# Full attention, then two windowed-attention and gated feed-forward layers, one core

A Trainium2 kernel in raw Bass, and a series of changes to it. Each change is traced through the code, then its result is given.

The kernel projects each token tile to queries, keys and values, runs full attention over 2048 keys for 32 head-batch pairs, and then applies two layers of windowed attention and gated feed-forward. Each engine walks its own instruction stream, and semaphores order the accesses to shared SBUF and PSUM buffers. In `attention_phase` TensorE writes `scores` into three PSUM banks, ScalarE exponentiates them into the `probs` ring, and TensorE's `weigh` accumulates the ring's tiles into the one-bank `pv`, which ScalarE copies to `o_stage` once per head. The row maxima of later heads are scored into `aux` ahead of use, taken by VectorE, split by GpSimd, and brought back as extra rows of `q_stack`. A hardware loop covers three heads a turn, and each waiting engine lowers its semaphores by the turn's rises.

## The inputs

The reference program's inputs, by name, type and shape:

~~~text
L0_attn_x: float32 [2, 2048, 256]
L0_attn_Wq: float32 [256, 256]
L0_attn_bq: float32 [256]
L0_attn_Wk: float32 [256, 256]
L0_attn_bk: float32 [256]
L0_attn_Wv: float32 [256, 256]
L0_attn_bv: float32 [256]
L0_attn_Wo: float32 [256, 256]
L0_attn_bo: float32 [256]
L0_ffn_wqkv: float32 [2, 256, 1536]
L0_ffn_q_scale: float32 [2, 64]
L0_ffn_k_scale: float32 [2, 64]
L0_ffn_wo: float32 [2, 512, 256]
L0_ffn_ln_g: float32 [2, 256]
L0_ffn_ln_b: float32 [2, 256]
L0_ffn_w1: float32 [2, 256, 1364]
L0_ffn_b1: float32 [2, 1364]
L0_ffn_w2: float32 [2, 682, 256]
L0_ffn_b2: float32 [2, 256]
~~~

## The kernel

This version passes the check below. Parts that the changes do not touch are left out, as marked.

~~~python
from contextlib import ExitStack
import concourse.bass as bass
import numpy as np
from concourse import mybir
F32 = mybir.dt.float32
BF16 = mybir.dt.bfloat16
F32R = mybir.dt.float32r
ACT = mybir.ActivationFunctionType
ALU = mybir.AluOpType
AX = mybir.AxisListType
P = 128
B, T, C = 2, 2048, 256
NT = B * T // P
TB = T // P
H1, D1 = 16, 16
NH = B * H1
NC = C // P
EPS = 1e-5
def identities(nc, block, ident, identb, made):
    @block.gpsimd
    def _(pool):
        nc.gpsimd.memset(ident[:], 0.0).then_inc(made, 1)
        pool.wait_ge(made, 1)
        nc.gpsimd.affine_select(out=ident[:], in_=ident[:], compare_op=ALU.not_equal, fill=1.0,
                                base=0, pattern=[[-1, P]], channel_multiplier=1).then_inc(made, 1)
        pool.wait_ge(made, 2)
        nc.gpsimd.tensor_copy(identb[:], ident[:]).then_inc(made, 1)
UNROLL = 4
class Step:
    def __init__(self, t, skipped, turn, tiles):
        self.t, self.skipped, self.turn = t, skipped, turn
        self.tiles = tiles
    def exists(self, d):
        return 0 <= self.t + self.skipped + d < self.tiles
    def layer(self, d):
        return (self.t + self.skipped + d) // NT
    def first(self, d):
        return self.turn is None and (self.t + self.skipped + d) % NT < 2
    def position(self, d):
        v = (self.t + self.skipped + d) % NT // 2
        return v if self.turn is None else v + UNROLL // 2 * self.turn
    def tile(self, d):
        return (self.t + self.skipped + d) % 2 * TB + self.position(d)
    def slot(self, d, n=4):
        return (self.t + d) % n
class Waiter:
    def __init__(self, eng):
        self.eng, self.sems, self.fallen = eng, {}, {}
    def on(self, sem, per_step, when=lambda step: True):
        self.sems[sem.name] = (sem, per_step, when)
        self.fallen[sem.name] = 0
        return sem
    def upto(self, sem, count):
        self.eng.wait_ge(sem, count - self.fallen[sem.name])
    def fall(self, steps):
        for sem, per_step, when in self.sems.values():
            rises = per_step * sum(when(step) for step in steps)
            if rises:
                self.eng.sem_inc(sem, -rises)
                self.fallen[sem.name] += rises
# ... lines 61 to 75 left out
GROUP = 4
QKV_LEAD = 4
def project_phase(nc, ins, x_sb, V1, qk_dram, ident, identb):
    with ExitStack() as ctx:
        sb = lambda n, s, d=F32: ctx.enter_context(nc.sbuf_tensor(n, s, d))
        ps = lambda n, s, d=F32: ctx.enter_context(nc.psum_tensor(n, s, d))
        sem = nc.alloc_semaphore
        HD = D1 // 2
# ... lines 84 to 118 left out
        STORES = 8
        CHUNKS = (slice(0, 1), slice(1, 4), slice(4, TB), slice(TB, NT))
        FIRST_OF_CHUNK = {chunk.start: c for c, chunk in enumerate(CHUNKS)}
# ... lines 122 to 127 left out
        def _(sp):
# ... lines 129 to 131 left out
            for g in range(NT // GROUP):
                b, tokens = g * GROUP // TB, slice(g * GROUP % TB * P, (g * GROUP % TB + GROUP) * P)
                sp.wait_ge(qkT_split, GROUP * (g + 1))
                for part, tile in enumerate((hiT, loT)):
                    for c in range(4):
                        heads = slice(b * H1 + c % 2 * (H1 // 2), b * H1 + (c % 2 + 1) * (H1 // 2))
                        rows = qk_dram[c // 2, part, heads].rearrange("h d t -> (h d) t")
                        sp.dma_start(rows[:, tokens], tile[:, g % 2, c].bitcast(F32)).then_inc(stored[g % 2], 16)
# ... lines 140 to 142 left out
        def _(dve):
            for t in steps:
# ... lines 145 to 154 left out
                    dve.wait_ge(w_rounded, 2)
                    nc.vector.tensor_tensor(w_lo[:], w_sb[:], w_hi[:], ALU.subtract)
                    nc.vector.tensor_tensor(bias_lo[:], bias_sb[:], bias_hi[:], ALU.subtract).then_inc(w_split, 1)
                if exists(t + 1):
                    s = (t + 1) % 2
                    dve.wait_ge(xT_rounded, t + 2)
                    nc.vector.tensor_tensor(xT_lo[:, s], psT[:, s, 0:C], xT_hi[:, s], ALU.subtract).then_inc(xT_split, 1)
                if exists(t + 4):
                    dve.wait_ge(stats_made, t + 5)
                    nc.vector.bn_aggr(mv[:, (t + 4) % 4, :], stats[:, (t + 4) % 4, :]).then_inc(mv_made, 1)
                if exists(t):
                    s = t % 2
                    if t == 0:
                        dve.wait_ge(cos_loaded, 16)
                    dve.wait_ge(qk_copied, t + 1)
                    if t >= 2:
                        dve.wait_ge(rot_done, t - 1)
                    nc.vector.tensor_tensor(qk_cos[:, s].rearrange("p (h d) -> p h d", d=HD), psQK[:, s].rearrange("p (h d) -> p h d", d=HD),
                                            cos_sb[:, t % TB, :].unsqueeze(1).to_broadcast([P, 4 * H1, HD]), ALU.mult).then_inc(cos_done, 1)
                if exists(t - 1):
                    s = (t - 1) % 2
                    dve.wait_ge(sin_done, t)
                    dve.wait_ge(cos_done, t)
                    nc.vector.tensor_tensor(qk_rot[:, s], qk_cos[:, s], qk_sin[:, s], ALU.add).then_inc(rot_done, 1)
                if exists(t - 2):
                    v = t - 2
                    g, at = v // GROUP, v % GROUP
                    dve.wait_ge(qkT_rounded, v + 1)
                    if g >= 2 and at == 0:
                        dve.wait_ge(stored[g % 2], 16 * STORES * (g // 2))
                    nc.vector.tensor_tensor(loT[:, g % 2, :, at * P:(at + 1) * P], psR[:, v % 2].rearrange("p (c t) -> p c t", c=4),
                                            hiT[:, g % 2, :, at * P:(at + 1) * P], ALU.subtract).then_inc(qkT_split, 1)
        @block.gpsimd
        def _(pool):
# ... lines 189 to 191 left out
            for t in steps:
# ... lines 193 to 198 left out
                if exists(t):
# ... lines 200 to 203 left out
                    o = qk_sin[:, t % 2].rearrange("p (h s d) -> p h s d", s=2, d=HD)
                    for half in range(2):
                        sn = sin_sb[:, t % TB, half, :].unsqueeze(1).to_broadcast([P, 2 * H1, HD])
                        last = nc.gpsimd.tensor_tensor(out=o[:, :, half], in0=v[:, :, 1 - half], in1=sn, op=ALU.mult)
                    last.then_inc(sin_done, 1)
        @block.tensor
        def _(pe):
            pe.wait_ge(ident_made, 3)
            pe.wait_ge(ones_made, 1)
            for t in steps:
                if exists(t + 1):
                    pe.wait_ge(xn_made, t + 2)
                    for k in range(NC):
                        last = nc.tensor.transpose(psT[:, (t + 1) % 2, k * P:(k + 1) * P], xn[:, (t + 1) % 4, k * P:(k + 1) * P], ident[:])
                    last.then_inc(xT_in_psum, 1)
                if exists(t):
# ... lines 220 to 226 left out
                    for out, columns, done in ((psQK[:, s], slice(0, 2 * C), None), (psV[:, s, 0:C], slice(2 * C, 3 * C), proj_done)):
                        for n, part in enumerate((bias_hi, bias_lo)):
                            nc.tensor.matmul(out, ones_row[0:1, :], part[0:1, columns], start=(n == 0), stop=False)
                        for k in range(NC):
                            for n, (x_part, w_part) in enumerate(((xT_hi, w_hi), (xT_hi, w_lo), (xT_lo, w_hi))):
                                last = nc.tensor.matmul(out, x_part[:, s, k * P:(k + 1) * P], w_part[:, k, columns],
                                                        start=False, stop=(k == NC - 1 and n == 2))
                    last.then_inc(proj_done, 1)
                if exists(t - 2):
                    v = t - 2
                    pe.wait_ge(rot_done, v + 1)
                    if v >= 2:
                        pe.wait_ge(qkT_split, v - 1)
                    for c in range(4):
                        last = nc.tensor.transpose(psR[:, v % 2, c * P:(c + 1) * P], qk_rot[:, v % 2, c * P:(c + 1) * P], ident[:])
                    last.then_inc(qkT_in_psum, 1)
        @block.scalar
        def _(act):
# ... lines 245 to 248 left out
            for t in steps:
                if exists(t + 1):
                    s = (t + 1) % 2
                    act.wait_ge(xT_in_psum, t + 2)
                    nc.scalar.copy(xT_hi[:, s], psT[:, s, 0:C]).then_inc(xT_rounded, 1)
                if exists(t + 2):
                    s = (t + 2) % 4
                    act.wait_ge(nmr_made, t + 3)
                    nc.scalar.activation(xn[:, s], x_sb[:, t + 2, :], ACT.Identity, bias=nmr[:, s:s + 1], scale=rstd[:, s:s + 1]).then_inc(xn_made, 1)
                if t == -2:
                    act.wait_ge(weights_loaded, 16)
                    nc.scalar.copy(w_hi[:], w_sb[:]).then_inc(w_rounded, 1)
                    act.wait_ge(bias_loaded, 16)
                    nc.scalar.copy(bias_hi[:], bias_sb[:]).then_inc(w_rounded, 1)
                if exists(t):
                    b, s = t // TB, t % 2
                    act.wait_ge(proj_done, t + 1)
                    if t >= 2:
                        act.wait_ge(sin_done, t - 1)
                    nc.scalar.copy(qk[:, s], psQK[:, s]).then_inc(qk_copied, 1)
                    nc.scalar.copy(V1[:, b * H1:(b + 1) * H1, t % TB, :], psV[:, s, 0:C].rearrange("p (h d) -> p h d", h=H1)).then_inc(v_copied, 1)
                if exists(t - 2):
                    v = t - 2
                    g, at = v // GROUP, v % GROUP
                    act.wait_ge(qkT_in_psum, v + 1)
                    if g >= 2 and at == 0:
                        act.wait_ge(stored[g % 2], 16 * STORES * (g // 2))
                    nc.scalar.copy(hiT[:, g % 2, :, at * P:(at + 1) * P], psR[:, v % 2].rearrange("p (c t) -> p c t", c=4)).then_inc(qkT_rounded, 1)
SPLIT_ROWS = 3 * D1
SCORE_ROWS = SPLIT_ROWS + 2
SECOND = P // 2
BLOCKS = T // 512
BANKS1 = 3
UNITS = 2
PROBS = 8
BODY = 3
VW = 32
LEAD = 5
AHEAD = BLOCKS * (TB + LEAD) - 1
LOADS = 6
ROWS_STEP, OUT_STEP = TB - 3, 3
def mask_and_shift(nc, pool, mask_sb, shift_sb):
    mask_made, shift_made = nc.alloc_semaphore("mask_made"), nc.alloc_semaphore("shift_made")
    nc.gpsimd.memset(shift_sb[:], 0.0).then_inc(shift_made, 1)
    pool.wait_ge(shift_made, 1)
    nc.gpsimd.affine_select(out=shift_sb[:, 0], in_=shift_sb[:, 0], compare_op=ALU.not_equal, fill=1.0,
                            base=1, pattern=[[-1, P]], channel_multiplier=1)
    nc.gpsimd.affine_select(out=shift_sb[:, 1], in_=shift_sb[:, 1], compare_op=ALU.not_equal, fill=1.0,
                            base=-(P - 1), pattern=[[-1, P]], channel_multiplier=1)
    nc.gpsimd.memset(mask_sb[:], 0.0).then_inc(mask_made, 1)
    pool.wait_ge(mask_made, 1)
    nc.gpsimd.affine_select(out=mask_sb[:, :, 0:P], in_=mask_sb[:, :, 0:P], compare_op=ALU.is_ge, fill=NO_KEY,
                            base=0, pattern=[[0, 2], [1, P]], channel_multiplier=-1)
    nc.gpsimd.affine_select(out=mask_sb[:, :, P:], in_=mask_sb[:, :, P:], compare_op=ALU.is_ge, fill=NO_KEY,
                            base=0, pattern=[[0, 2], [-1, P]], channel_multiplier=1)
def attention_phase(nc, qk_dram, rows_dram, QO, V1, mask_sb, shift_sb, ident):
    with ExitStack() as ctx:
        sb = lambda n, s, d=F32: ctx.enter_context(nc.sbuf_tensor(n, s, d))
        ps = lambda n, s, d=F32: ctx.enter_context(nc.psum_tensor(n, s, d))
        sem = nc.alloc_semaphore
        q_stack = sb("q_stack", [P, BODY, T], F32R)
        k_stack = sb("k_stack", [P, BODY, T], F32R)
        v_ones = sb("v_ones", [P, BODY, TB, VW])
        probs = sb("probs", [P, PROBS, 512])
        mx = sb("mx", [P, BODY, TB, 2])
        head_max = sb("head_max", [P, BODY, TB])
        m_parts = sb("m_parts", [P, P])
        m_rows = sb("m_rows", [2 * TB, P], F32R)
        o_stage = sb("o_stage", [P, 512])
        rsum = sb("rsum", [P, BODY, TB])
        scores = ps("scores", [P, BANKS1, 512])
        aux = ps("aux", [P, UNITS, 2, 512])
        pv = ps("pv", [P, 512])
        consts_made, minus_ones_made, pool_step = sem("consts_made"), sem("minus_ones_made"), sem("pool_step")
        for_max_loaded, for_scores_loaded, rows_loaded = ([sem(f"{name}_loaded{slot}") for slot in range(BODY)] for name in ("for_max", "for_scores", "rows"))
        head_begun, rows_copied, rows_freed, rows_stored = (sem(n) for n in ("head_begun", "rows_copied", "rows_freed", "rows_stored"))
        scores_ready, probs_ready = sem("scores_ready"), sem("probs_ready")
        pv_done, pv_copied, v_made = sem("pv_done"), sem("pv_copied"), sem("v_made")
        max_in_psum, max_taken, maxima_taken, maxima_written = sem("max_in_psum"), sem("max_taken"), sem("maxima_taken"), sem("maxima_written")
        m_parts_made, rows_in_psum = sem("m_parts_made"), sem("rows_in_psum")
        rsum_made = sem("rsum_made")
        block = ctx.enter_context(nc.Block())
        def steps():
            return [(0, s) for s in range(LEAD, TB)] + [(1, s) for s in range(LEAD)]
        def max_item(d, s, j):
            a, local = divmod(BLOCKS * s + j + AHEAD, BLOCKS * TB)
            return d + a, local // BLOCKS, local % BLOCKS
        def aux_items(left):
            items = []
            for d, s in steps():
                for j in (0, 2):
                    a, tile, q = max_item(d, s, j)
                    if left >= a:
                        items.append((d, s, j, "max", (a, tile, q // 2)))
                if (d, s) == (0, ROWS_STEP) and left >= 1:
                    items.append((d, s, 3, "rows", 1))
                if (d, s) == (1, OUT_STEP):
                    items.append((d, s, 3, "out", 0))
            return items
        FIRST_ROWS = TB * 2 + 4
        PROLOGUE_ITEMS = (AHEAD + BLOCKS * LEAD) // 2 + 1
        assert len(aux_items(2)) % UNITS == 0 and PROLOGUE_ITEMS % UNITS == 0
        DVE_ITEMS = len(aux_items(2)) - 1
        def first_unit(left):
            return len(aux_items(1)) % UNITS if left == 0 else 0
        def all_heads(eng, head, per_head, per_slot=()):
            with eng.Fori(0, (NH - 2) // BODY) as m:
                for r in range(BODY):
                    head(r, m * BODY + r, 2)
                for semaphore, rises in per_head:
                    eng.sem_inc(semaphore, -BODY * rises)
                for semaphores, rises in per_slot:
                    for semaphore in semaphores:
# ... lines 362 to 365 left out
        def _(sp):
            def load(slot, n, row0, loaded):
                for stack, what, parts in ((q_stack, 0, (0, 1, 0)), (k_stack, 1, (0, 0, 1))):
                    for i, part in enumerate(parts):
                        sp.dma_start(stack[row0 + i * D1:row0 + (i + 1) * D1, slot, :].bitcast(F32), qk_dram[what, part, n]).then_inc(loaded[slot], 16)
            def load_rows(r, slot, n):
                sp.wait_ge(rows_copied, r + 1)
                sp.dma_start(rows_dram[n].rearrange("a (t c) -> (a t) c", c=P), m_rows[:].bitcast(F32)).then_inc(rows_stored, 16)
                sp.wait_ge(rows_stored, 16 * (r + 1))
                sp.dma_start(q_stack[SPLIT_ROWS:SCORE_ROWS, slot, :].bitcast(F32), rows_dram[n]).then_inc(rows_loaded[slot], 16)
            def head(r, n, left):
                if left > 0:
                    sp.wait_ge(head_begun, r + 1)
                    load((r + 1) % BODY, n + 1, 0, for_scores_loaded)
                if left > 1:
                    load((r + 2) % BODY, n + 2, SECOND, for_max_loaded)
                if left > 0:
                    load_rows(r + 1, (r + 1) % BODY, n + 1)
# ... lines 384 to 390 left out
        def _(pool):
            nc.gpsimd.memset(k_stack[SECOND // 2:SECOND].bitcast(F32), -1.0).then_inc(minus_ones_made, 1)
            pool.wait_ge(minus_ones_made, 1)
            nc.gpsimd.memset(m_parts[:], 0.0).then_inc(consts_made, 1)
            nc.gpsimd.memset(v_ones[:], 0.0).then_inc(consts_made, 1)
            pool.wait_ge(consts_made, 2)
            nc.gpsimd.memset(v_ones[:, :, :, D1:D1 + 1], 1.0)
            def chain(instruction):
                instruction.then_inc(pool_step, 1)
                pool.wait_ge(pool_step, 1)
                pool.sem_inc(pool_step, -1)
            def split_max_and_v(r, slot, n):
                pool.wait_ge(maxima_taken, r + 1)
                chain(nc.gpsimd.tensor_copy(m_parts[:, 0:TB].bitcast(F32R), head_max[:, slot]))
                nc.gpsimd.tensor_tensor(out=m_parts[:, TB:2 * TB], in0=head_max[:, slot], in1=m_parts[:, 0:TB], op=ALU.subtract).then_inc(m_parts_made, 1)
                nc.gpsimd.tensor_copy(v_ones[:, slot, :, 0:D1], V1[:, n]).then_inc(v_made, 1)
            def head(r, n, left):
                if left > 0:
                    split_max_and_v(r + 1, (r + 1) % BODY, n + 1)
            split_max_and_v(0, 0, 0)
            all_heads(pool, head, ((maxima_taken, 1),))
            mask_and_shift(nc, pool, mask_sb, shift_sb)
        @block.tensor
        def _(pe):
            ring = dict(item=0, dve=0, act=0, last=[])
            def ring_unit():
                if len(ring["last"]) == UNITS:
                    pe.wait_ge(*ring["last"].pop(0))
                ring["item"] += 1
                return (ring["item"] - 1) % UNITS
            def for_dve():
                ring["dve"] += 1
                ring["last"].append((max_taken, ring["dve"]))
            def score_for_max(r, tile, block_of_keys, begun=None):
                if (tile, block_of_keys) == (0, 0):
                    pe.wait_ge(for_max_loaded[r % BODY], 16 * LOADS * (r // BODY + 1))
                if block_of_keys % 2 == 0:
                    ring["unit"] = ring_unit()
                rows = slice(SECOND, SECOND + SPLIT_ROWS)
                last = nc.tensor.matmul(aux[:, ring["unit"], block_of_keys % 2], q_stack[rows, r % BODY, tile * P:(tile + 1) * P],
                                        k_stack[rows, r % BODY, block_of_keys * 512:(block_of_keys + 1) * 512], start=True, stop=True)
                if block_of_keys % 2 == 1:
                    last.then_inc(max_in_psum, 1)
                    for_dve()
                elif begun is not None:
                    last.then_inc(begun, 1)
            def maximum_rows(r):
                pe.wait_ge(m_parts_made, r + 1)
                unit = ring_unit()
                nc.tensor.transpose(aux[:, unit, 0, 0:P], m_parts[:], ident[:]).then_inc(rows_in_psum, 1)
                ring["act"] += 1
                ring["last"].append((rows_freed, ring["act"]))
            def score(r, s, j):
                item = BLOCKS * (TB * r + s) + j
                if item >= BANKS1:
                    pe.wait_ge(probs_ready, item - BANKS1 + 1)
                if (s, j) == (0, 0):
                    pe.wait_ge(for_scores_loaded[r % BODY], 16 * LOADS * (r // BODY + 1))
                    pe.wait_ge(rows_loaded[r % BODY], 16 * (r // BODY + 1))
                nc.tensor.matmul(scores[:, item % BANKS1], k_stack[0:SCORE_ROWS, r % BODY, s * P:(s + 1) * P],
                                 q_stack[0:SCORE_ROWS, r % BODY, j * 512:(j + 1) * 512], start=True, stop=True).then_inc(scores_ready, 1)
            def weigh(r, s):
                if s == 0:
                    pe.wait_ge(v_made, r + 1)
                    if r:
                        pe.wait_ge(pv_copied, r)
                pe.wait_ge(probs_ready, BLOCKS * (TB * r + s + 1))
                for j in range(BLOCKS):
                    last = nc.tensor.matmul(pv[VW * j:VW * (j + 1), :], v_ones[:, r % BODY, s, :], probs[:, (BLOCKS * s + j) % PROBS],
                                            start=(s == 0), stop=(s == TB - 1), tile_position=(0, VW * j))
                last.then_inc(pv_done, 1)
            def output_item(r):
                pe.wait_ge(pv_copied, r + 1)
                unit = ring_unit()
                for c in range(4):
                    last = nc.tensor.transpose(aux[:, unit, 0, c * P:(c + 1) * P], o_stage[:, c * P:(c + 1) * P], ident[:])
                last.then_inc(max_in_psum, 1)
                for_dve()
            def step(r, d, s, left, first=False):
                for j in range(BLOCKS):
                    if left >= d:
                        score(r + d, s, j)
                    a, tile, block_of_keys = max_item(d, s, j)
                    if left >= a:
                        score_for_max(r + a, tile, block_of_keys, head_begun if (d, s, j) == (0, LEAD, 1) else None)
                    if j == 2 and s == 0 and not first:
                        weigh(r + d - 1, TB - 1)
                    elif j == 2 and s and left >= d:
                        weigh(r + d, s - 1)
                    if j == 2 and (d, s) == (0, ROWS_STEP) and left >= 1:
                        maximum_rows(r + 1)
                    if j == 2 and (d, s) == (1, OUT_STEP) and not first:
                        output_item(r)
            def head(r, n, left):
                if r == 0:
                    ring.update(start, last=list(start["last"]))
                for d, s in steps():
                    step(r, d, s, left)
            for m in range(AHEAD):
                score_for_max(m // (BLOCKS * TB), m // BLOCKS % TB, m % BLOCKS)
                if m == 2 * FIRST_ROWS - 1:
                    maximum_rows(0)
            for s in range(LEAD):
                step(-1, 1, s, 2, first=True)
            assert ring["item"] == PROLOGUE_ITEMS + 1
            start = dict(ring, last=list(ring["last"]))
            all_heads(pe, head, ((m_parts_made, 1), (v_made, 1), (pv_copied, 1), (probs_ready, BLOCKS * TB), (max_taken, DVE_ITEMS), (rows_freed, 1)),
                      ((for_max_loaded, 16 * LOADS), (for_scores_loaded, 16 * LOADS), (rows_loaded, 16)))
        @block.scalar
        def _(act):
            def copy_rows(r, unit):
                act.wait_ge(rows_in_psum, r + 1)
                nc.scalar.copy(m_rows[:], aux[0:2 * TB, unit, 0, 0:P]).then_inc(rows_copied, 1)
                act.drain().then_inc(rows_freed, 1)
            def exponentiate(r, s, j):
                item = BLOCKS * (TB * r + s) + j
                act.wait_ge(scores_ready, item + 1)
                if j == 0 and TB * r + s >= 2:
                    act.wait_ge(pv_done, TB * r + s - 1)
                nc.scalar.activation(probs[:, item % PROBS], scores[:, item % BANKS1], ACT.Exp, scale=float(D1) ** -0.5).then_inc(probs_ready, 1)
            def head(r, n, left):
                for d, s in steps():
                    if (d, s) == (1, 1):
                        act.wait_ge(pv_done, TB * (r + 1))
                        nc.scalar.copy(o_stage[:], pv[:]).then_inc(pv_copied, 1)
                    for j in range(BLOCKS):
                        if (d, s, j) == (0, ROWS_STEP, 3) and left >= 1:
                            place = [what[3] for what in aux_items(left)].index("rows")
                            copy_rows(r + 1, (first_unit(left) + place) % UNITS)
                        if left >= d:
                            exponentiate(r + d, s, j)
            copy_rows(0, FIRST_ROWS % UNITS)
            for s in range(LEAD):
                for j in range(BLOCKS):
                    exponentiate(0, s, j)
            all_heads(act, head, ((rows_in_psum, 1), (scores_ready, BLOCKS * TB), (pv_done, TB)))
        @block.vector
        def _(dve):
            taken = [0]
            def next_item():
                taken[0] += 1
                dve.wait_ge(max_in_psum, taken[0])
            def take_max(slot, tile, half, unit):
                next_item()
                nc.vector.reduce_max(mx[:, slot, tile, half:half + 1], aux[:, unit].rearrange("p a k -> p (a k)"), AX.X).then_inc(max_taken, 1)
                if (tile, half) == (TB - 1, 1):
                    dve.drain().then_inc(maxima_written, 1)
                    dve.wait_ge(maxima_written, 1)
                    dve.sem_inc(maxima_written, -1)
                    nc.vector.tensor_tensor(head_max[:, slot], mx[:, slot, :, 0], mx[:, slot, :, 1], ALU.max).then_inc(maxima_taken, 1)
            def write_output(r, n, unit):
                next_item()
                item = aux[:, unit, 0].rearrange("p (c j d) -> p c j d", c=4, j=4)
                nc.vector.reciprocal(rsum[:, r].rearrange("p (c j) -> p c j", c=4), item[:, :, :, D1]).then_inc(rsum_made, 1)
                dve.wait_ge(rsum_made, 1)
                dve.sem_inc(rsum_made, -1)
                nc.vector.tensor_tensor(QO[:, n].rearrange("p (j c) d -> p c j d", j=4), item[:, :, :, 0:D1],
                                        rsum[:, r].rearrange("p (c j) -> p c j", c=4).unsqueeze(3).to_broadcast([P, 4, 4, D1]),
                                        ALU.mult).then_inc(max_taken, 1)
            def head(r, n, left):
                if r == 0:
                    taken[0] = start
                for at, (d, s, j, kind, what) in enumerate(aux_items(left)):
                    unit = (first_unit(left) + at) % UNITS
                    if kind == "max":
                        take_max((r + what[0]) % BODY, what[1], what[2], unit)
                    if kind == "out":
                        write_output(r, n, unit)
            units = [("max", u) for u in range((AHEAD + BLOCKS * LEAD) // 2)]
            units.insert(FIRST_ROWS, ("rows", 0))
            for at, (kind, u) in enumerate(units):
# ... lines 562 to 565 left out
OUT_SEGMENTS = ((-2, 7, 0), (5, UNROLL, 6), (29, 8, 0))
def output_phase(nc, ins, x_sb, QO, ident, x1_dram, load_weights):
    with ExitStack() as ctx:
        sb = lambda n, s, d=F32: ctx.enter_context(nc.sbuf_tensor(n, s, d))
        ps = lambda n, s, d=F32: ctx.enter_context(nc.psum_tensor(n, s, d))
# ... lines 571 to 589 left out
        STORES = (0, 6, 11, 14, TB)
# ... lines 591 to 593 left out
        def _(sp):
            sp.dma_start(w_sb[:], ins["wo1"].rearrange("(k p) n -> p k n", p=P)).then_inc(weights_loaded, 16)
            sp.dma_start(bias_sb[:], ins["bo1"].partition_broadcast(P)).then_inc(weights_loaded, 16)
            load_weights(sp)
            for start, end in zip(STORES, STORES[1:]):
                sp.wait_ge(x1_normed, B * end)
                sp.dma_start(x1_out[:, :, start:end], x1_sb[:, :, start:end]).then_inc(x1_stored, 16)
            sp.wait_ge(x1_stored, 16 * (len(STORES) - 1))
# ... lines 602 to 635 left out
        def _(act):
            w = Waiter(act)
            w.on(oT_in_psum, 1), w.on(nmr_made[0], 1), w.on(nmr_made[1], 1)
            def normalise(dst, src, j, s, made):
                nc.scalar.activation(dst, src, ACT.Identity, bias=nmr[:, j, s:s + 1], scale=rstd[:, j, s:s + 1]).then_inc(made, 1)
            for st in walk(w, OUT_SEGMENTS, NT):
                if st.exists(1):
                    w.upto(oT_in_psum, st.t + 2)
                    nc.scalar.copy(oT[:, st.slot(1)], psT[:, st.slot(1), 0:C]).then_inc(oT_copied, 1)
                if st.exists(2):
                    b = (st.t + 2) % 2
# ... lines 647 to 651 left out
                if st.exists(-5):
                    w.upto(nmr_made[1], st.t - 4)
                    normalise(x_sb[:, st.tile(-5), :], x1_sb[:, (st.t - 5) % 2, st.position(-5), :], 1, st.slot(-5), x1_normed)
        @block.vector
        def _(dve):
# ... lines 657 to 659 left out
            def minus_mean_rstd(j, v, s):
                w.upto(rstd_made[j], v + 1)
                nc.vector.scalar_tensor_tensor(nmr[:, j, s:s + 1], mv[:, j, s, 0:1], -1.0, rstd[:, j, s:s + 1], ALU.mult, ALU.mult).then_inc(nmr_made[j], 1)
            def statistics(j, v, s, src):
                nc.vector.bn_stats(stats[:, j, s, :], src).then_inc(stats_made[j], 1)
            def mean_and_variance(j, v, s):
                w.upto(stats_made[j], v + 1)
                nc.vector.bn_aggr(mv[:, j, s, :], stats[:, j, s, :]).then_inc(mv_made[j], 1)
            for st in walk(w, OUT_SEGMENTS, NT):
# ... lines 669 to 672 left out
                if st.exists(-3):
                    w.upto(y_normed_made, t - 2)
                    x1_tile = x1_sb[:, (t - 3) % 2, st.position(-3), :]
                    nc.vector.tensor_tensor(x1_tile, y_normed[:, st.slot(-3)], x_sb[:, st.tile(-3), :], ALU.add).then_inc(x1_written, 1)
# ... lines 677 to 686 left out
LAYERS = 2
SPLIT_STEPS = (-2, -1)
H2, D2 = 8, 64
INNER = H2 * D2
HID = 682
HW = HID // P
HR = P // 2
HC = HW + 1
assert HID % P <= HR
W1_CHUNKS = 2 * HW + 1
NO_KEY = -1e30
PAIRS = ((0, 2), (4, 6), (1, 3), (5, 7))
PLACE = {h: (j, u) for j, pair in enumerate(PAIRS) for u, h in enumerate(pair)}
BANKS = 8
ITEMS = ([("xT", 2, "act", 0), ("qT", 1, "act", 1), ("kT", 1, "act", 2), ("shift", -1, "dve", 3)]
# ... lines 702 to 706 left out
TILE_OF = {name: d for name, d, _, _ in ITEMS}
READY_FOR = {name: r for name, _, r, _ in ITEMS}
BANK_OF = {name: b for name, _, _, b in ITEMS}
FREES = {"act": ["qT", "kT", "PT0", "PT2", "hT", "oT", "v"],
         "dve": ["xT", "PT1", "PT3", "shift", "q", "k", "H0", "H1", "H2", "S0", "S1", "Y", "S2", "S3", "F"]}
FREED_BY = {name: r for r, names in FREES.items() for name in names}
SEGMENTS = ((-2, 5, 0), (3, UNROLL, 6), (27, 8, 0), (35, UNROLL, 6), (59, 8, 0))
def last_layer(d):
    return lambda step: step.exists(d) and step.layer(d) == LAYERS - 1
def nth_last(step, d):
    before = sum((turns - 1) * steps for first, steps, turns in SEGMENTS if turns and first < NT)
    return step.t + before + d - (LAYERS - 1) * NT
# ... lines 719 to 736 left out
class Weights:
    def __init__(self, nc, ctx):
        sb = lambda n, s, d=F32: ctx.enter_context(nc.sbuf_tensor(n, s, d))
# ... lines 740 to 755 left out
    def x1_places(self, free_space):
        places, at = [], 0
        spaces = [t[:, 0].rearrange("p k n -> p (k n)") for t in (self.w1, self.w2, self.wo)] + [free_space]
        for space, loaded in zip(spaces, self.x1_loaded):
            n = min(space.shape[1] // C, NT - at)
            places.append((slice(at, at + n), space[:, 0:n * C].rearrange("p (t c) -> p t c", c=C), loaded))
            at += n
        assert at == NT
        return places
    def load(self, sp, ins):
        def rows_last(name, l):
            return ins[name][l].rearrange("(k p) n -> p k n", p=P)
# ... lines 768 to 778 left out
def feed_forward_phase(nc, weights, x_sb, free_space, x1_dram, x1_places, mask_sb, shift_sb, ident, identb):
    with ExitStack() as ctx:
        sb = lambda n, s, d=F32: ctx.enter_context(nc.sbuf_tensor(n, s, d))
# ... lines 782 to 785 left out
        def buffers_in(space):
            used = [0]
            def take(*shape):
                n = int(np.prod(shape))
                view = space[:, used[0]:used[0] + n]
                used[0] += n
                assert used[0] <= space.shape[1]
                names = "abcd"[:len(shape)]
                return view.rearrange(f"p ({' '.join(names)}) -> p {' '.join(names)}", **dict(zip(names, shape)))
            return take
# ... lines 796 to 819 left out
        PT = after_split[1](4, 2, 2, P)
# ... lines 821 to 835 left out
        ps = [ctx.enter_context(nc.psum_tensor(f"bank{b}", [P, 512], F32)) for b in range(BANKS)]
# ... lines 837 to 854 left out
        def _(sp):
            sp.wait_ge(first_layer_done, 1)
            for tiles, place, loaded in x1_places[:-1]:
                sp.dma_start(place, x1_dram[:, tiles]).then_inc(loaded, 16)
        @block.gpsimd
        def _(pool):
# ... lines 861 to 869 left out
            for st in walk(w, SEGMENTS, LAYERS * NT):
                t = st.t
                if st.exists(-1):
# ... lines 873 to 876 left out
                    nc.gpsimd.tensor_tensor(out=x_sb[:, st.tile(-1), :], in0=x_mid[:, st.slot(-1)], in1=b2_sb[:, st.layer(-1)], op=ALU.add).then_inc(x_b2_made, 1)
# ... lines 878 to 883 left out
                if st.exists(3):
                    nc.gpsimd.tensor_copy(x_stage[:, st.slot(3, 2)], x_sb[:, st.tile(3), :]).then_inc(x_staged, 1)
# ... lines 886 to 897 left out
        def _(pe):
# ... lines 899 to 903 left out
            def read(name, v):
                w.upto(freed_sem[FREED_BY[name]], freed[name, v])
            def begin(name, v):
                before = last_in_bank.get(BANK_OF[name])
                if before:
                    read(*before)
                last_in_bank[BANK_OF[name]] = (name, v)
                return bank(name)
            def end(instruction, name):
                instruction.then_inc(ready_sem[READY_FOR[name]], 1)
            for st in walk(w, SEGMENTS, LAYERS * NT):
# ... lines 915 to 945 left out
                if st.exists(2):
# ... lines 947 to 949 left out
                    L = st.layer(2)
# ... lines 951 to 1013 left out
        def _(act):
# ... lines 1015 to 1019 left out
            def item(name, v):
                w.upto(for_act, ready[name, v])
                return bank(name)
            def round_wqkv(layer):
                act.wait_ge(loaded_pe[layer], 16 * 4)
                for a in range(3):
                    columns = slice(a * INNER, (a + 1) * INNER)
                    nc.scalar.copy(wqkv_hi[:, layer, :, columns], wqkv_sb[:, layer, :, columns]).then_inc(wqkv_rounded, 1)
            for st in walk(w, SEGMENTS, LAYERS * NT):
                t = st.t
                if t == SPLIT_STEPS[0] and st.turn is None:
                    round_wqkv(0)
                if st.exists(2):
# ... lines 1033 to 1036 left out
                    nc.scalar.copy(carry_hi[:, st.slot(2)], src[:, C - 1:C])
                    nc.scalar.copy(xT_hi[:, s, P + 1:], src[:, P:C - 1]).then_inc(xT_rounded, 1)
                if st.exists(1):
                    src = item("qT", t + 1)
                    nc.scalar.copy(qT[:].rearrange("p c t -> p (c t)"), src[:]).then_inc(by_act, 1)
                    src = item("kT", t + 1)
                    nc.scalar.copy(kT[:, st.slot(1)].rearrange("p c t -> p (c t)"), src[:]).then_inc(by_act, 1)
                if st.exists(0):
                    for j in (0, 2):
                        src = item(f"PT{j}", t).rearrange("p (u b q) -> p u b q", u=2, b=2)
                        b0 = 1 if st.first(0) else 0
                        nc.scalar.copy(PT[:, j, :, b0:], src[:, :, b0:]).then_inc(by_act, 1)
                if st.exists(2):
                    for a, name in enumerate(("q", "k")):
# ... lines 1051 to 1058 left out
                if st.exists(0):
                    src = item("oT", t)
                    nc.scalar.copy(oT[:].rearrange("p c t -> p (c t)"), src[:]).then_inc(by_act, 1)
                if st.exists(2):
                    src = item("v", t + 2)
                    nc.scalar.copy(v_sb[:, st.slot(2)], src[:]).then_inc(by_act, 1)
                if t == SPLIT_STEPS[1] and st.turn is None:
                    round_wqkv(1)
                if last_layer(-3)(st):
                    w.upto(fnmr_made, nth_last(st, -3) + 1)
                    x_tile = x_sb[:, st.tile(-3), :]
# ... lines 1070 to 1091 left out
        def _(dve):
# ... lines 1093 to 1102 left out
            def item(name, v):
                if READY_FOR[name] == "dve":
                    w.upto(for_dve, ready[name, v])
                return bank(name)
            def split_wqkv(layer):
                for a in range(3):
                    dve.wait_ge(wqkv_rounded, 3 * layer + a + 1)
                    columns = slice(a * INNER, (a + 1) * INNER)
                    nc.vector.tensor_tensor(wqkv_lo[:, layer, :, columns], wqkv_sb[:, layer, :, columns],
                                            wqkv_hi[:, layer, :, columns], ALU.subtract).then_inc(wqkv_split, 1)
            def hidden(st, j):
                t = st.t
                w.upto(gate_made, 3 * (t - 1) + j + 1)
                for i in range(2):
                    chunk = 2 * j + i
                    rows, column = (slice(0, P), chunk) if chunk < HW else (slice(0, HR), 2 * HW)
                    last = nc.vector.scalar_tensor_tensor(act_T[rows, chunk], bank(f"H{j}")[rows, i * P:(i + 1) * P],
                                                          b1_dve[rows, st.layer(-1), column:column + 1], gate[rows, chunk], ALU.add, ALU.mult)
                last.then_inc(by_dve, 1)
            for st in walk(w, SEGMENTS, LAYERS * NT):
# ... lines 1123 to 1140 left out
                if last_layer(-2)(st):
# ... lines 1142 to 1144 left out
                    nc.vector.bn_stats(fstats[:, st.slot(-2)], x_sb[:, st.tile(-2), :]).then_inc(fstats_made, 1)
# ... lines 1146 to 1181 left out
                for j in range(4):
                    if st.exists(1):
                        src = item(f"S{j}", t + 1).rearrange("p (u k) -> p u k", u=2)
                        nc.vector.tensor_reduce(negmax[:, j], src[:, :, P if st.first(1) else 0:], AX.X, ALU.max, negate=True).then_inc(max_made, 1)
                    if j == 1 and st.exists(2):
                        w.upto(rot_made, t + 3)
# ... lines 1188 to 1190 left out
                for j in range(4):
                    if st.exists(1):
# ... lines 1193 to 1195 left out
                        p4 = probs[:, j, :, P if st.first(1) else 0:]
                        nc.vector.tensor_tensor(p4, p4, rsums[:, j].unsqueeze(2).to_broadcast([P, 2, P if st.first(1) else 2 * P]), ALU.mult).then_inc(by_dve, 1)
                    if j == 1 and st.exists(0):
                        src = item("Y", t)
                        nc.vector.tensor_tensor(x_mid[:, st.slot(0)], src[:, 0:C], x_sb[:, st.tile(0), :], ALU.add).then_inc(by_dve, 1)
                if st.exists(-1):
                    src = item("F", t - 1)
                    w.upto(x_b2_made, t)
                    nc.vector.tensor_tensor(x_sb[:, st.tile(-1), :], src[:, 0:C], x_sb[:, st.tile(-1), :], ALU.add).then_inc(by_dve, 1)
def final_phase(nc, x_sb, x1_dram, x1_places, out):
# ... lines 1206 to 1208 left out
    STEP = 3
# ... lines 1210 to 1229 left out
        def _(pool):
            for here, place, loaded, _ in by_pool:
                pool.wait_ge(loaded, 16)
                nc.gpsimd.tensor_tensor(out=x_sb[:, here], in0=x_sb[:, here], in1=place, op=ALU.add).then_inc(sum_made_pool, 1)
        @block.vector
        def _(dve):
            for here, place, loaded, _ in by_dve:
                dve.wait_ge(loaded, 16)
                nc.vector.tensor_tensor(x_sb[:, here], x_sb[:, here], place, ALU.add).then_inc(sum_made_dve, 1)
def program(nc, ins, out):
    with ExitStack() as ctx:
        hold = lambda c, n, s, d=F32: c.enter_context(nc.sbuf_tensor(n, s, d))
# ... lines 1242 to 1246 left out
        x1_dram = nc.dram_tensor("x1_dram", (P, NT, C), F32).ap()
        qk_dram = nc.dram_tensor("qk_dram", (2, 2, NH, D1, T), F32).ap()
        rows_dram = nc.dram_tensor("rows_dram", (NH, 2, T), F32).ap()
        with ExitStack() as till_fed:
            QO = hold(till_fed, "QO", [P, NH, TB, D1])
# ... lines 1252 to 1261 left out
def kernel(**inputs):
# ... lines 1263 to 1278 left out
    def chunked(w, axis):
        a, gate = np.split(w, 2, axis=axis)
        (a, a_rest), (gate, gate_rest) = (np.split(x, [HW * P], axis=axis) for x in (a, gate))
        pad = [(0, 0)] * w.ndim
        pad[axis] = (0, HR - HID % P)
        return np.concatenate([a, gate, np.pad(a_rest, pad), np.pad(gate_rest, pad)], axis=axis)
    def by_partition(w):
        return w.reshape(LAYERS, -1, P).transpose(2, 0, 1)
# ... lines 1287 to 1308 left out
    ins = {k: nc.dram_tensor("in_" + k, v.shape, mybir.dt.from_np(v.dtype), kind="ExternalInput").ap()
           for k, v in arrays.items()}
    out = nc.dram_tensor("out_0", (B, T, C), F32, kind="ExternalOutput").ap()
# ... lines 1312 to 1315 left out
~~~

## The check

Each version is built for the chip and then run in the instruction-level simulator with its race detector on. The run must end, and the outputs must be finite and agree with the reference within bounds. A version can fail by a data race (a PSUM bank conflict among them), a semaphore race, a deadlock, NaN or inf, wrong values, a read of memory that it has not written, or a refusal by the build. The simulator fills memory that was never written with NaN and refuses most reads of bytes that still belong to an earlier tile.

## Change 1, to the kernel above

~~~diff
--- before.py
+++ after.py
@@ -280,9 +280,10 @@
 BLOCKS = T // 512
 BANKS1 = 3
 UNITS = 2
-PROBS = 8
+PROBS = 3 * BLOCKS
 BODY = 3
 VW = 32
+HALF = 256
 LEAD = 5
 AHEAD = BLOCKS * (TB + LEAD) - 1
 LOADS = 6
@@ -449,16 +450,24 @@
                     pe.wait_ge(rows_loaded[r % BODY], 16 * (r // BODY + 1))
                 nc.tensor.matmul(scores[:, item % BANKS1], k_stack[0:SCORE_ROWS, r % BODY, s * P:(s + 1) * P],
                                  q_stack[0:SCORE_ROWS, r % BODY, j * 512:(j + 1) * 512], start=True, stop=True).then_inc(scores_ready, 1)
-            def weigh(r, s):
+            def weigh(r, s, half):
                 if s == 0:
                     pe.wait_ge(v_made, r + 1)
                     if r:
                         pe.wait_ge(pv_copied, r)
                 pe.wait_ge(probs_ready, BLOCKS * (TB * r + s + 1))
+                columns = slice(half * HALF, (half + 1) * HALF)
                 for j in range(BLOCKS):
-                    last = nc.tensor.matmul(pv[VW * j:VW * (j + 1), :], v_ones[:, r % BODY, s, :], probs[:, (BLOCKS * s + j) % PROBS],
-                                            start=(s == 0), stop=(s == TB - 1), tile_position=(0, VW * j))
-                last.then_inc(pv_done, 1)
+                    last = nc.tensor.matmul(pv[VW * j:VW * (j + 1), columns], v_ones[:, r % BODY, s, :], probs[:, (BLOCKS * (TB * r + s) + j) % PROBS, columns],
+                                            start=(s == 0 and half == 0), stop=(s == TB - 1 and half == 1), skip_group_check=True, tile_position=(0, VW * j))
+                if half == 1:
+                    last.then_inc(pv_done, 1)
+            def weigh_earlier(r, d, s, back, half, left, first):
+                if s >= back:
+                    if left >= d:
+                        weigh(r + d, s - back, half)
+                elif not first:
+                    weigh(r + d - 1, TB + s - back, half)
             def output_item(r):
                 pe.wait_ge(pv_copied, r + 1)
                 unit = ring_unit()
@@ -473,10 +482,10 @@
                     a, tile, block_of_keys = max_item(d, s, j)
                     if left >= a:
                         score_for_max(r + a, tile, block_of_keys, head_begun if (d, s, j) == (0, LEAD, 1) else None)
-                    if j == 2 and s == 0 and not first:
-                        weigh(r + d - 1, TB - 1)
-                    elif j == 2 and s and left >= d:
-                        weigh(r + d, s - 1)
+                    if j == 0:
+                        weigh_earlier(r, d, s, 2, 1, left, first)
+                    if j == (3 if s == 1 else 2):
+                        weigh_earlier(r, d, s, 1, 0, left, first)
                     if j == 2 and (d, s) == (0, ROWS_STEP) and left >= 1:
                         maximum_rows(r + 1)
                     if j == 2 and (d, s) == (1, OUT_STEP) and not first:
@@ -505,15 +514,15 @@
             def exponentiate(r, s, j):
                 item = BLOCKS * (TB * r + s) + j
                 act.wait_ge(scores_ready, item + 1)
-                if j == 0 and TB * r + s >= 2:
-                    act.wait_ge(pv_done, TB * r + s - 1)
+                if j == 0 and item >= PROBS:
+                    act.wait_ge(pv_done, TB * r + s - PROBS // BLOCKS + 1)
                 nc.scalar.activation(probs[:, item % PROBS], scores[:, item % BANKS1], ACT.Exp, scale=float(D1) ** -0.5).then_inc(probs_ready, 1)
             def head(r, n, left):
                 for d, s in steps():
-                    if (d, s) == (1, 1):
-                        act.wait_ge(pv_done, TB * (r + 1))
-                        nc.scalar.copy(o_stage[:], pv[:]).then_inc(pv_copied, 1)
                     for j in range(BLOCKS):
+                        if (d, s, j) == (1, 1, 1):
+                            act.wait_ge(pv_done, TB * (r + 1))
+                            nc.scalar.copy(o_stage[:], pv[:]).then_inc(pv_copied, 1)
                         if (d, s, j) == (0, ROWS_STEP, 3) and left >= 1:
                             place = [what[3] for what in aux_items(left)].index("rows")
                             copy_rows(r + 1, (first_unit(left) + place) % UNITS)
~~~

The change widens `probs` to three key tiles, splits `weigh` into two column halves issued at different steps, and moves the `pv` copy after `exponentiate` of block 0. Two things are to be checked: whether each half accumulates in `pv` correctly with `start` only on the first, and whether every `probs` slot keeps its tile until the `pv_done` that `exponentiate` awaits.

`pv` is one bank, and block `j` writes the 32 partitions at `VW * j`, one quadrant. The Trainium skill's PSUM page says a starting matmul clears the written-bits of the whole bank in its quadrants. Half 0 of tile 0 starts at step 1, `j` 3, after the old head's last `weigh` at `j` 0. Half 1 follows at step 2, `j` 0, finds columns 256 to 511 clear and overwrites; later tiles add.

The copy awaits `pv_done` 16(r+1), raised by that `j` 0 matmul. Of ScalarE's work TensorE's `j` 3 score needs nothing past the `exponentiate` ahead of the copy, and the new head's first `weigh` awaits `pv_copied`. No circle forms, and `pv` stays untouched meanwhile.

Number tiles t = 16r+s. Writer and reader both use slot (4t+j) % 12, and three heads are 192 = 16·12 items, so a loop turn keeps the mapping. Tile t overwrites tile t-3. Its wait is `pv_done` ≥ t-2, raised only by half 1 of tile t-3, and matmuls complete in order, so half 0 is covered. That half is issued at step t-1, `j` 0, behind a score that awaits `probs_ready` 4t-6, and itself awaits 4(t-2); ScalarE has reached 4t before tile t, and has made any copy that a head's first `weigh` needs.

Verdict: it passes the check.

Result: the version passed the check.

## Change 2, on top of change 1

~~~diff
--- before.py
+++ after.py
@@ -519,10 +519,10 @@
                 nc.scalar.activation(probs[:, item % PROBS], scores[:, item % BANKS1], ACT.Exp, scale=float(D1) ** -0.5).then_inc(probs_ready, 1)
             def head(r, n, left):
                 for d, s in steps():
+                    if (d, s) == (1, 1):
+                        act.wait_ge(pv_done, TB * (r + 1))
+                        nc.scalar.copy(o_stage[:], pv[:]).then_inc(pv_copied, 1)
                     for j in range(BLOCKS):
-                        if (d, s, j) == (1, 1, 1):
-                            act.wait_ge(pv_done, TB * (r + 1))
-                            nc.scalar.copy(o_stage[:], pv[:]).then_inc(pv_copied, 1)
                         if (d, s, j) == (0, ROWS_STEP, 3) and left >= 1:
                             place = [what[3] for what in aux_items(left)].index("rows")
                             copy_rows(r + 1, (first_unit(left) + place) % UNITS)
~~~

The change moves the ScalarE copy of `pv` into `o_stage` back ahead of all four `exponentiate` calls of step (1, 1). Two things are to be checked: whether TensorE can reach `pv_done` of `TB * (r + 1)` without a `probs_ready` from that step, and whether `pv` holds the finished head, unwritten by the next, until `pv_copied` rises.

For r = 0 the copy awaits `pv_done` 16, raised by `weigh(0, 15, 1)`, which TensorE issues at step (1, 1), `j` 0. Ahead of it stands `score(1, 1, 0)`, item 68, which awaits `probs_ready` 66; ScalarE reached 68 at the end of step (1, 0). The `score_for_max` there has block (4 + 83) % 4 = 3, so it takes no new `aux` unit and waits for none. The `weigh` itself awaits `probs_ready` 64. Nothing on this path needs an `exponentiate` of step (1, 1), so the copy is reached.

The matmul that raises `pv_done` to 16 is the head's last write to `pv`, and matmuls complete in program order, so all 16 tiles and both halves are in. The next write is `weigh(1, 0, 0)` at `j` 3 of the same step, behind `pe.wait_ge(pv_copied, r)` with r = 1. Its step's `j` 3 score awaits `probs_ready` 69, given by the first `exponentiate` after the copy. ScalarE therefore reads a finished bank alone, and TensorE proceeds once the copy is done.

Verdict: it passes the check.

Result: the version passed the check.

## Change 3, to the kernel above

~~~diff
--- before.py
+++ after.py
@@ -280,9 +280,10 @@
 BLOCKS = T // 512
 BANKS1 = 3
 UNITS = 2
-PROBS = 8
+PROBS = 3 * BLOCKS
 BODY = 3
 VW = 32
+HALF = 256
 LEAD = 5
 AHEAD = BLOCKS * (TB + LEAD) - 1
 LOADS = 6
~~~

The change raises `PROBS` from 8 to 12 slots and adds a constant `HALF`, leaving the code that uses the ring as it was. Two things are to be checked: whether the `pv_done` wait in `exponentiate` protects each `probs` slot from early overwriting, and whether `exponentiate` and `weigh` compute the same slot for the same tile in every head.

The ring now holds three tiles of four slots, so the tile at head r, step s is written over the tile three earlier. `exponentiate` awaits `pv_done` of `TB * r + s - 1`, the `weigh` two tiles back. That is stricter than three tiles require, provided each `weigh` reads the slots of its own tile.

`exponentiate` writes slot `item % PROBS`, with `item` containing 64r. `weigh` reads `(BLOCKS * s + j) % PROBS`, without r. With 8 slots 64r vanished; 64 % 12 = 4 and 128 % 12 = 8. At r = 2 the first tile lies in slots 8 to 11, yet `weigh(2, 0)` reads 0 to 3. Slot (128 + 4) % 12 = 0 is the target of `exponentiate(2, 1, 0)`, which awaits no `weigh` past the last of head 1. `weigh(2, 0)` in turn awaits `v_made`, `pv_copied` 2, which ScalarE raises ahead of step 1's `exponentiate` calls, and its own tile's `probs_ready` 132, and it is issued after three scores of step 1. The read and the write of slot 0 are unordered.

At r = 1 `weigh` reads the preceding tile's slots, ordered but wrong; values are compared only after the run, so the race comes first.

Verdict: it fails with a data race.

Result: the version failed with a data race.

~~~text
RaceCondition: Single-core race (core 0)
READ(probs) without proper synchronization with prior op WRITE(probs) which is Activation instruction #304, but this READ is only synchronized with Activation instructions through #303.
Prior Instruction I-4305 : ACT Activation wait:S[pv_done]>=32 out=[dt.float32@probs_set:[[6144, 128], [1, 512]]] in=[dt.float32@scores_set:[[1536, 128], [1, 512]], 0, 0.25, 0] func=ActivationFunctionType.Exp  update:S[probs_ready]++1
Current Instruction I-3170 :  PE Matmult wait:S[probs_ready]>=132 out=[dt.float32@pv_set:[[512, 32], [1, 512]]] in=[dt.float32@probs_set:[[6144, 128], [1, 512]], dt.float32@v_ones_set+1024:[[1536, 128], [1, 32]]] start_tensor_calc=True stop_tensor_calc=False tile_size=(128, 32) tile_position=(0, 0) 
~~~

## Change 4, on top of change 1

~~~diff
--- before.py
+++ after.py
@@ -514,8 +514,8 @@
             def exponentiate(r, s, j):
                 item = BLOCKS * (TB * r + s) + j
                 act.wait_ge(scores_ready, item + 1)
-                if j == 0 and item >= PROBS:
-                    act.wait_ge(pv_done, TB * r + s - PROBS // BLOCKS + 1)
+                if j == 0 and TB * r + s >= 2:
+                    act.wait_ge(pv_done, TB * r + s - 1)
                 nc.scalar.activation(probs[:, item % PROBS], scores[:, item % BANKS1], ACT.Exp, scale=float(D1) ** -0.5).then_inc(probs_ready, 1)
             def head(r, n, left):
                 for d, s in steps():
~~~

The change makes `exponentiate` wait for `pv_done` of the tile two steps back, where it waited for the tile three steps back. Two things are to be checked: whether TensorE can issue the second-half `weigh` behind that count without a `probs_ready` that ScalarE withholds, and whether the wait at a head's start is compatible with the `pv_copied` wait in `weigh`.

Number tiles t = 16r+s. `exponentiate` of tile t, block 0, now awaits `pv_done` ≥ t-1, raised by half 1 of tile t-2. TensorE issues that half at step t, `j` 0, behind the score of item 4t, which awaits `probs_ready` 4t-2, and a `score_for_max` of block 3, which takes no `aux` unit. The half awaits `probs_ready` 4(t-1). ScalarE has reached 4t by then, so nothing it withholds is needed. The ring reuses a slot after three tiles; a wait on tile t-2 also covers tile t-3, since matmuls complete in order.

At a head's start, steps (1, 0) and (1, 1) await halves of the old head's tiles 14 and 15, for which `weigh` has no `pv_copied` wait. Step (1, 2) awaits `weigh(r + 1, 0, 1)`, which does need `pv_copied` r+1. ScalarE made that copy at (1, 1, 1), whose own wait is `pv_done` 16(r+1), already met for block 0 of that step. TensorE's `j` 3 score there needs block 0's `probs_ready` and no later one. Each wait points to work already released.

Verdict: it passes the check.

Result: the version passed the check.

## Change 5, to the kernel above

~~~diff
--- before.py
+++ after.py
@@ -510,10 +510,10 @@
                 nc.scalar.activation(probs[:, item % PROBS], scores[:, item % BANKS1], ACT.Exp, scale=float(D1) ** -0.5).then_inc(probs_ready, 1)
             def head(r, n, left):
                 for d, s in steps():
-                    if (d, s) == (1, 1):
-                        act.wait_ge(pv_done, TB * (r + 1))
-                        nc.scalar.copy(o_stage[:], pv[:]).then_inc(pv_copied, 1)
                     for j in range(BLOCKS):
+                        if (d, s, j) == (1, 1, 1):
+                            act.wait_ge(pv_done, TB * (r + 1))
+                            nc.scalar.copy(o_stage[:], pv[:]).then_inc(pv_copied, 1)
                         if (d, s, j) == (0, ROWS_STEP, 3) and left >= 1:
                             place = [what[3] for what in aux_items(left)].index("rows")
                             copy_rows(r + 1, (first_unit(left) + place) % UNITS)
~~~

The change moves the ScalarE copy of `pv` into `o_stage` from before step (1, 1) to after its first `exponentiate`. Two things are to be checked: whether that `exponentiate` can finish without needing a `weigh` that waits on `pv_copied`, and whether `pv` stays unwritten by the next head until the later copy is done.

For r = 0, `exponentiate(1, 1, 0)` belongs to tile 17 and awaits `pv_done` 16. That count comes from `weigh(0, 15)`, issued at step (1, 0), `j` 2; its `pv_copied` wait stands under `if s == 0` and does not apply to s = 15. It also awaits `scores_ready` 69, from item 68, which TensorE issues at step (1, 1), `j` 0, after `probs_ready` 66, reached in step (1, 0). So this `exponentiate` finishes, and the copy behind it finds `pv_done` 16 already met.

`weigh(1, 0)` is the next write to `pv`. TensorE issues it at step (1, 1), `j` 2, behind `pe.wait_ge(pv_copied, r)` with r = 1, and the copy alone raises that semaphore. The scores ahead of it, items 68 to 70, need `probs_ready` up to 68, so TensorE arrives there without the later blocks. Until the copy completes `pv` holds head 0's sum, and ScalarE reads the bank alone. `exponentiate(1, 2, 0)` then awaits `pv_done` 17, given by `weigh(1, 0)` after the copy. The chain has no circle.

Verdict: it passes the check.

Result: the version passed the check.
